# A change to a kernel

A Trainium2 kernel in Tile. Each change is traced through the code before it is run; then its result is given, and at the end why.

## The inputs

From the reference program:

~~~python
kernel_name = 'mk_gnn_preln_d1_gnn_r16_5f8bbf'
~~~

The reference program's inputs, by name, type and shape:

~~~text
x: float32 [6250, 256]
src: int32 [100000]
dst: int32 [100000]
L0_gnn_W1_self: float32 [256, 512]
L0_gnn_W1_neigh: float32 [256, 512]
L0_gnn_b1: float32 [512]
L0_gnn_W2_pool: float32 [512, 512]
L0_gnn_b2_pool: float32 [512]
L0_gnn_W2_self: float32 [512, 512]
L0_gnn_W2_neigh: float32 [512, 512]
L0_gnn_b2: float32 [512]
L0_gnn_W3_neigh: float32 [512, 512]
L0_gnn_b3: float32 [512]
L0_gnn_W4_self: float32 [512, 512]
L0_gnn_W4_neigh: float32 [512, 512]
L0_gnn_b4: float32 [512]
L0_gnn_W_fc: float32 [512, 256]
L0_gnn_b_fc: float32 [256]
~~~

## The kernel

This version passes the check below. Parts that the changes do not touch are left out, as marked.

~~~python
import math
from contextlib import ExitStack
import concourse.bass as bass
import concourse.tile as tile
from concourse import mybir
from concourse.masks import make_identity
from concourse._compat import with_exitstack
F32 = mybir.dt.float32
BF16 = mybir.dt.bfloat16
F16 = mybir.dt.float16
F8 = mybir.dt.float8e4
I32 = mybir.dt.int32
# ... lines 13 to 20 left out
G = 4
# ... lines 22 to 26 left out
EARLY = (6, 38)
MADE_AT = 64
FIRST_AT = 112
EARLY_AT = 250
def _edges_below(n, E, N):
    f = math.sqrt(min(n, N) / N)
    return E * f, Z_SIGMA * math.sqrt(E * f * (1.0 - f))
def _edges_between(lo, hi, E, N):
    p = math.sqrt(min(hi, N) / N) - math.sqrt(lo / N)
    return E * p + Z_SIGMA * math.sqrt(E * p * (1.0 - p))
# ... lines 37 to 64 left out
):
# ... lines 66 to 70 left out
    NT = (N + P - 1) // P
# ... lines 72 to 74 left out
    T = (E + P - 1) // P
# ... lines 76 to 81 left out
    EX = JR * P * P
# ... lines 83 to 111 left out
    k_of = [math.ceil(_edges_between(lo, hi, E, N) / P) for lo, hi in zip(first_of, first_of[1:])]
# ... lines 113 to 144 left out
    with tc.tile_pool(name="pads", bufs=1) as pp:
# ... lines 146 to 178 left out
    LOOKS = ((0, 13), (13, 25), (25, 37), (37, NT))
# ... lines 180 to 186 left out
    at = 0
    for g0, g1 in g_of:
        m_at.append(at)
        at += g1 - g0 + 1
# ... lines 191 to 197 left out
    def bank(pool, tag, name, shape=None, bufs=None):
        t = pool.tile([P, FH], F32, tag=one_tag.get(id(pool), tag), name=name, **({"bufs": bufs} if bufs else {}))
        if shape is None:
            return t
        n = math.prod(shape)
# ... lines 203 to 283 left out
    def build_narrow(d, keys, pool, psb, copies):
        sk, mk, r0 = keys
        work = []
        held = {}
        for v in range(WT2):
# ... lines 289 to 302 left out
            def run(v=v):
# ... lines 304 to 320 left out
                def look(n):
                    s0, s1 = LOOKS[n]
                    at = NW1 + len(LOOKS) * (d - H1) + n
                    many = pool.tile([P, 13, P], BF16, name="many", bufs=1)
                    nc.scalar.activation(many[:, : s1 - s0, :], A[:, s0:s1, :], AF.Relu,
                                         bias=less, accum_out=most[:, at : at + 1])
# ... lines 327 to 336 left out
    class Hub:
        def __init__(self, work=(), look=LOOK):
            self.look = look
            self.work, self.hot_at = [], []
            self.done = 0
# ... lines 342 to 351 left out
        def left(self):
            return len(self.work) - self.done
        def rest(self):
            at = set(self.hot_at[: self.hot])
            return [(None if i in at else w[0], w[1])
                    for i, w in enumerate(self.work) if i >= self.done]
        def advance(self, to):
            while self.done < min(to, len(self.work)):
                if self.work[self.done][0]:
                    self.passed += 1
                while self.hot < min(self.passed + self.look, len(self.hot_at)):
                    self.work[self.hot_at[self.hot]][0]()
                    self.hot += 1
                self.work[self.done][1]()
                self.done += 1
    def sums(pool, psg, table, F, srcT, keyT, jb, h, done, deep, hub, wait=0, counts=0, todo=None, rest=0,
# ... lines 368 to 374 left out
        before = hub.done
# ... lines 376 to 387 left out
        for g in range(g_of[h][0], NG):
            pg = bank(psg, "pg", "pg", (2 * F if wide else F + counts,))
            n = min(G, T - g * G)
            for k in range(n):
# ... lines 392 to 407 left out
                at = j - j0 + 1
                if at > wait:
                    hub.advance(before + math.ceil((len(hub.work) - before) * (at - wait)
# ... lines 411 to 421 left out
            for d in range(h, NT):
# ... lines 423 to 433 left out
                if g == g1:
                    todo.append(done(d, acc.pop(d)))
# ... lines 436 to 442 left out
    def dense(ss, block, rows, F, psd, done, extra=0, wide=False):
        hold = {}
        def run(s):
# ... lines 446 to 458 left out
            if s == ss[-1]:
                done(hold[0])
        return [lambda s=s: run(s) for s in ss]
    G2 = 2
    upto2 = ctx.enter_context(ExitStack())
# ... lines 464 to 466 left out
    same = ahead.tile([P, T], F32, name="samef")
# ... lines 468 to 510 left out
    layer1 = ctx.enter_context(ExitStack())
# ... lines 512 to 532 left out
    with ExitStack() as pro:
# ... lines 534 to 787 left out
        for d in range(H1, NT):
            last = d == NT - 1
            ends = (g_of[d][0] * G * P, EX if last else (g_of[d][1] + 1) * G * P,
                    offs[b_of[d][0]], EX if last else offs[b_of[d][1] + 1])
            for k in range(4):
                nc.gpsimd.memset(lim[:, k, d : d + 1], float(ends[k]))
        for g in range(NT // LG):
# ... lines 795 to 800 left out
            made.advance(part0 * (g + 1) // (NT // LG))
# ... lines 802 to 809 left out
    with ExitStack() as on:
# ... lines 811 to 868 left out
    layer1.close()
# ... lines 870 to 957 left out
    with tc.tile_pool(name="fl2c", bufs=1) as ck, ExitStack() as late:
        pst = psm = late.enter_context(tc.tile_pool(name="pst2", bufs=3, space=PSUM))
        one_tag[id(pst)] = "pw"
        psd = late.enter_context(tc.tile_pool(name="psd2", bufs=2, space=PSUM))
        psb = late.enter_context(tc.tile_pool(name="psb2", bufs=2, space=PSUM))
        psr = late.enter_context(tc.tile_pool(name="psr2", bufs=1, space=PSUM))
# ... lines 964 to 972 left out
        xmore = late.enter_context(tc.tile_pool(name="xrows2", bufs=3))
# ... lines 974 to 1014 left out
        wk = late.enter_context(tc.tile_pool(name="fl2", bufs=2))
        top = late.enter_context(ExitStack())
# ... lines 1017 to 1053 left out
                t = wk.tile([P, FH], F32, name="tot", bufs=4)
                nc.gpsimd.indirect_dma_start(
                    out=t, out_offset=None, in_=rows2[0 : run_at[b] + n_of[b], :],
                    in_offset=bass.IndirectOffsetOnAxis(ap=rows_of[b][:, d : d + 1], axis=0),
                )
                tots.append(t)
            th = wk.tile([P, 2 * KI, P], F32, name="th2", bufs=2)
            nc.scalar.dma_start(th, tab_t[d].rearrange("p (k n) -> p k n", n=P))
            return tots, th
        def done2(d):
            tots, th = totals(d)
            for _ in range(6):
                yield
            hm = tots[0]
            for t in tots[1:]:
                nc.vector.tensor_tensor(hm, hm, t, op=ALU.max)
            yield
            pt = bank(pst, "pt", "pt_hTf", (KH, P))
            for j in range(KH):
                nc.tensor.transpose(pt[:, j, :], hm[:, j * P : (j + 1) * P], ident)
            yield
            hT = wk.tile([P, KH, P], F32, name="hTf")
            nc.scalar.copy(hT, pt)
            yield
            pm = bank(psm, "pm", "pm_prf")
            for k in range(KI):
                nc.tensor.matmul(pm, th[:, k, :], usA[:, k, :], start=(k == 0), stop=False)
            yield
            for k in range(KI):
                nc.tensor.matmul(pm, th[:, KI + k, :], usB[:, k, :], start=False, stop=False)
            yield
            for c in range(KH):
                nc.tensor.matmul(pm, hT[:, c, :], un[:, c, :], start=False, stop=(c == KH - 1))
                if c == 1:
                    yield
            yield
            yield
            yield
            r3 = early_pool[0].tile([P, 3 * FH], BF16, name="r3", bufs=2 * BATCH + 1)
            hi, mid, lo = (r3[:, i * FH : (i + 1) * FH] for i in range(3))
            nc.scalar.copy(hi, pm)
            yield
            yield
            if d < H3:
                add3(d, pm)
            pr = wk.tile([P, FH], F32, name="prf")
            nc.vector.tensor_sub(pr, pm, hi)
            yield
            nc.scalar.copy(mid, pr)
            yield
            yield
            nc.vector.tensor_sub(lo, pr, mid)
            nc.sync.dma_start(tab_r[d * P : (d + 1) * P, :], r3)
            if EARLY[0] <= d < EARLY[1]:
                ready.append((d, r3))
                if len(ready) == BATCH or d == EARLY[0]:
                    early_products()
            yield
        BATCH = 4
        ready = []
        early = Hub()
        early_pool = []
        summed = []
        def take_sums():
            while summed:
                add3(*summed.pop(0))
        def early_products():
            batch = dict(ready)
            ss = sorted(batch)
            ready.clear()
            for d in range(H3):
                got = {}
                def load(d=d, got=got):
                    got[0] = early_pool[0].tile([P, BATCH, P], F8, name="ae", bufs=LOOK + 3)
                    nc.sync.dma_start(got[0][:, : len(ss), :].bitcast(BF16),
                                      tab_a[d, :, ss[0] : ss[-1] + 1, :])
                work = dense(ss, lambda s, got=got: got[0][:, s - ss[0], :],
                             lambda s: batch[s], FH, psd, lambda v, d=d: summed.append((d, v)))
                def then(w):
                    take_sums()
                    w()
                early.add([(load, work[0])] + [lambda w=w, i=i: then(w) if i == 1 else w()
# ... lines 1136 to 1141 stand in the diff
            for ds in (range(H1, H3), range(H3, H4))
        )
        hub = Hub(first + rest, 12)
        def step(put, held, st, row):
            nc.vector.scalar_tensor_tensor(put, held, st, row, op0=ALU.mult, op1=ALU.max)
        def stored(b, r0, rows):
# ... lines 1148 to 1154 stand in the diff
        for b in reversed(range(NB)):
            tb = BLOCKS[b]
            t0 = offs[b] // P
            run = psr.tile([P, FH], F32, name="run")
            for s0 in range(0, tb, G2):
                X = (xmore if at // G2 % 2 else xpool).tile([P, G2, FH], F32, name="X2")
                for k in range(G2):
                    t = t0 + s0 + k
                    nc.gpsimd.indirect_dma_start(
                        out=X[:, k, :], out_offset=None, in_=tab_p,
                        in_offset=bass.IndirectOffsetOnAxis(ap=srcI[:, t : t + 1], axis=0),
                    )
                    row, st = X[:, k, :], same[:, t : t + 1]
                    if s0 + G2 >= tb:
                        step(row, X[:, 0, :] if k else run, st, row)
                        if k:
                            stored(b, s0 // 2, X)
                    elif k == 0 and s0:
                        step(run, run, st, row)
                    elif k:
                        held = run if s0 else X[:, 0, :]
                        if s0 == 0:
                            step(run, held, st, row)
                        step(X[:, 0, :], row, st, held)
                        if s0:
                            step(run, run, st, row)
                        stored(b, s0 // 2, X[:, :1, :])
                    at += 1
                    if at > 8:
                        next(steps, None)
                        if todo and next(todo[0], 0) == 0:
                            todo.pop(0)
                    if at == MADE_AT:
                        for _ in steps:
                            pass
                        top.close()
                        early_pool.append(
                            top.enter_context(tc.tile_pool(name="early3", bufs=1)))
                    if at <= EARLY_AT:
                        hub.advance(math.ceil(len(first) * max(0, at - 16) / (EARLY_AT - 16)))
# ... lines 1195 to 1205 stand in the diff
                        if next(g, 0) == 0:
                            now.remove(g)
            end = carry(b, X[:, 1, :])
            next(end)
            ends.append(end)
            last_b = b
        for _ in end:
            pass
        tiles += [d for d in reversed(range(NT)) if b_of[d][0] == 0]
        while tiles or now:
            if tiles and len(now) < 2:
                now.append(done2(tiles.pop(0)))
            for g in list(now):
                if next(g, 0) == 0:
                    now.remove(g)
        for f in copies:
# ... lines 1222 to 1227 stand in the diff
    upto2.close()
    def stream(pool, chunks):
        got = {}
        where = {(d, s): i for i, (d, s0, s1) in enumerate(chunks) for s in range(s0, s1)}
        def load(i):
            if i >= len(chunks):
                return
            d, s0, s1 = chunks[i]
            got[i] = pool.tile([P, 7, P], F8, name="ac", bufs=5)
            t = got[i][:, : s1 - s0, :]
            nc.scalar.dma_start(t.bitcast(BF16), tab_a[d, :, s0:s1, :])
        for i in range(4):
            load(i)
        def block(d, s):
            i = where[d, s]
            if s == chunks[i][1]:
                load(i + 4)
            return got[i][:, s - chunks[i][1], :]
        return block
    def resident(pool, table, F, s0, s1):
        zt = pool.tile([P, s1 - s0, 3 * F], BF16, name=f"zt{s0}", bufs=1)
        nc.sync.dma_start(zt, table[s0 * P : s1 * P, :].rearrange("(c p) f -> p c f", p=P))
        return {s: zt[:, s - s0, :] for s in range(s0, s1)}
    with ExitStack() as on:
        psd = on.enter_context(tc.tile_pool(name="psd3", bufs=2, space=PSUM))
        psg = on.enter_context(tc.tile_pool(name="psg3", bufs=3, space=PSUM))
        psm = on.enter_context(tc.tile_pool(name="psm3", bufs=2, space=PSUM))
        zk = on.enter_context(tc.tile_pool(name="fz4", bufs=1))
        Z4 = {}
        z4_kept = ((13, 20), (20, 27), (27, 34), (34, 41), (41, 45))
        z4_late = ((0, 7), (7, 13), (45, NT))
        for s0, s1 in z4_kept:
            zt = zk.tile([P, s1 - s0, 3 * FO], BF16, name=f"zt{s0}", bufs=1)
            Z4.update({s: zt[:, s - s0, :] for s in range(s0, s1)})
        with tc.tile_pool(name="fl3", bufs=2) as wk:
            def done3(d, acc):
                q = wk.tile([P, FH], F32, name="q", bufs=2)
                if d < H3:
                    nc.vector.tensor_add(q, acc, acc3[d])
                    nc.vector.scalar_tensor_tensor(q, q, rgcn[:, d : d + 1], qrow,
                                                   op0=ALU.mult, op1=ALU.add)
                else:
                    if d in Z3:
                        z = Z3[d]
                    else:
                        z = wk.tile([P, 3 * FH], BF16, name="zown", bufs=2)
                        nc.sync.dma_start(z, tab_r[d * P : (d + 1) * P, :])
                        yield 1
                        yield 1
                        yield 1
                    own = bank(psm, "pm", "pm_own")
                    for part in range(3):
                        nc.tensor.matmul(own, ident_b, z[:, part * FH : (part + 1) * FH],
                                         start=(part == 0), stop=(part == 2))
                    yield 1
                    nc.vector.tensor_add(acc, acc, own)
                    nc.vector.scalar_tensor_tensor(q, acc, rgcn[:, d : d + 1], qrow,
                                                   op0=ALU.mult, op1=ALU.add)
                q3 = Z4[d] if d in Z4 else wk.tile([P, 3 * FO], BF16, name="q3")
                parts(q[:, FO:], FO, q3)
                nc.sync.dma_start(tab_s[d * P : (d + 1) * P, :], q3)
                nc.sync.dma_start(xq[d * P : (d + 1) * P, :], q[:, :FO])
                yield 1
            late = ((EARLY[1], 44), (44, NT), (0, EARLY[0]))
            Z3 = {}
            for s0, s1 in late:
                Z3.update(resident(wk, tab_r, FH, s0, s1))
            block = stream(wk, [(d, s0, s1) for d in range(H3) for s0, s1 in late])
            todo = []
            work = []
            for d in range(H3):
                work += dense([s for s0, s1 in late for s in range(s0, s1)], lambda s, d=d: block(d, s), lambda s: Z3[s], FH, psd,
                              lambda acc, d=d: todo.append(done3(d, acc)))
            sums(wk, psg, tab_r, FH, srcE, keyE, jb, H3, done3, 11, Hub(work), wait=14, todo=todo)
        settle(zk, on.enter_context(tc.tile_pool(name="flp", bufs=1, space=PSUM)))
        with tc.tile_pool(name="fl4", bufs=2) as wk:
            def done4(d, acc):
                n = P if d < NFULL else NREM
                xr = wk.tile([P, FI], F32, name="xr4", bufs=3)
                nc.scalar.dma_start(xr[:n, :], x[d * P : d * P + n, :])
# ... lines 1308 to 1332 left out
            hub.advance(2 * nk)
# ... lines 1334 to 1338 left out
def general_path(
    ctx: ExitStack,
# ... lines 1341 to 1360 left out
):
# ... lines 1362 to 1366 left out
    NT = (N + P - 1) // P
    NFULL = N // P
    NREM = N - NFULL * P
    T = (E + P - 1) // P
# ... lines 1371 to 1403 left out
    before = const.tile([P, P], F32, name="before")
    nc.vector.tensor_scalar(before, diff, 0.0, None, op0=ALU.is_gt)
# ... lines 1406 to 1409 left out
    same = const.tile([P, T], F32, name="same")
# ... lines 1411 to 1418 left out
    with tc.tile_pool(name="edges", bufs=1) as ep:
# ... lines 1420 to 1449 left out
        with tc.tile_pool(name="sort", bufs=1) as sp:
# ... lines 1451 to 1517 left out
    with tc.tile_pool(name="cm", bufs=1) as cp:
# ... lines 1519 to 1560 left out
    gather1 = ctx.enter_context(ExitStack())
    x1p = gather1.enter_context(tc.tile_pool(name="x1", bufs=4))
    hpool = gather1.enter_context(tc.tile_pool(name="hp", bufs=2))
    with tc.tile_pool(name="ln", bufs=3) as lp:
# ... lines 1565 to 1625 left out
    def carry(last, run, F, op):
        with tc.tile_pool(name="carry", bufs=1) as cp:
# ... lines 1628 to 1659 left out
    def total(pool, run, i, F, bufs=6):
        t = pool.tile([P, F], F32, name="tot", bufs=bufs)
# ... lines 1662 to 1676 left out
    def self_part():
        with tc.tile_pool(name="self", bufs=2) as sp:
# ... lines 1679 to 1697 left out
    def weight_products():
        with tc.tile_pool(name="wt", bufs=1) as wp:
# ... lines 1700 to 1760 left out
    def node_rows():
        with tc.tile_pool(name="nr", bufs=1) as np_:
# ... lines 1763 to 1804 left out
    gather1.close()
    node_rows()
    with tc.tile_pool(name="l1", bufs=2) as wk:
# ... lines 1808 to 1832 left out
    with tc.tile_pool(name="x2", bufs=6) as xp:
        aggregate(xp, tab_hp, run_h, FH, 2, ALU.max)
    with tc.tile_pool(name="l2", bufs=2) as wk:
# ... lines 1836 to 1844 left out
    with tc.tile_pool(name="x3", bufs=6) as xp:
        aggregate(xp, tab_pr, run_h, FH, 2, ALU.add)
    with tc.tile_pool(name="l3", bufs=3) as wk:
# ... lines 1848 to 1858 left out
    with tc.tile_pool(name="x4", bufs=6) as xp:
        aggregate(xp, tab_q, run_i, FO, 4, ALU.add)
    with tc.tile_pool(name="l4", bufs=3) as wk:
# ... lines 1862 to 1894 left out
~~~

## The check

Each version is built for the chip and then run in the instruction-level simulator with its race detector on. The run must end, and the outputs must be finite and agree with the reference within bounds. A version can fail by a data race, a semaphore race, a deadlock, NaN or inf, wrong values, a read of memory that it has not written, or a refusal by the build. The simulator fills memory that was never written with NaN and refuses most reads of bytes that still belong to an earlier tile. Tile gives a tile its slot at its first write; tiles of one tag take their slots in the order in which the code first writes them, while other ready work may be reordered; a deadlock over slots is found when the kernel is built.

## Change 1, to the kernel above

~~~diff
--- before.py
+++ after.py
@@ -1136,6 +1136,8 @@
                                                for i, w in enumerate(work[1:])])
         todo = [chains(), node_rows(wk, psm)]
         steps = products2(wpool)
+        in_order = late.enter_context(ExitStack())
+        in_order.enter_context(tc.manual_schedule(engines={mybir.EngineType.DVE, mybir.EngineType.Activation, mybir.EngineType.PE, mybir.EngineType.Pool, mybir.EngineType.SP}))
         copies = []
         first, rest = (
             [w for d in ds for w in build_narrow(d, (skR, mkR, RB1), wk, psb, copies)]
@@ -1148,7 +1150,7 @@
             n = rows.shape[1]
             nc.sync.dma_start(
                 runs[b][r0 * P : (r0 + n) * P, :].rearrange("(g p) f -> p g f", p=P), rows)
-        tiles, begun2 = [], 0
+        tiles, begun2, begun_at = [], 0, 0
         ends = []
         now = []
         at = 0
@@ -1195,11 +1197,13 @@
                     else:
                         hub.advance(len(first) + math.ceil(
                             len(rest) * (at - EARLY_AT) / (T - 100 - EARLY_AT)))
-                    early.advance(early.done + math.ceil(early.left() / 40))
+                    early.advance(early.done + math.ceil(early.left() / 32))
                     if s0 + k > 2 and ends and next(ends[0], 0) == 0:
                         ends.pop(0)
                         tiles += [d for d in reversed(range(NT)) if b_of[d][0] == last_b]
-                    if tiles and not ends and begun2 < NT * (at - FIRST_AT) / (T - 20 - FIRST_AT):
+                    if (tiles and not ends and at >= begun_at + 11
+                            and begun2 < NT * (at - FIRST_AT) / (T - 20 - FIRST_AT)):
+                        begun_at = at
                         now.append(done2(tiles.pop(0)))
                         begun2 += 1
                     for g in list(now):
@@ -1222,6 +1226,7 @@
             f()
         early.advance(len(early.work))
         take_sums()
+        in_order.close()
         nc.vector.tensor_scalar(most[:, :NW1], most[:, :NW1], less, None, op0=ALU.add)
         nc.vector.tensor_reduce(bad[:, 3:4], most, AX.X, ALU.max)
         nc.vector.tensor_scalar(bad[:, 3:4], bad[:, 3:4], 0.0, None, op0=ALU.is_gt)
~~~

### Trace

1. The hunks in order.
- Hunk 1 enters `tc.manual_schedule(engines={DVE, Activation, PE, Pool, SP})` on a new `in_order` stack inside `late`. No buffer changes, but the order in which work is written becomes binding on five queues.
- Hunk 2 adds the Python integer `begun_at`.
- Hunk 3 changes the rate of `early` from `left/40` to `left/32` per trip, and requires 11 trips between starts of `done2`. Tags touched in time: `tot`(4), `th2`(2), `pw`(3 banks), `hTf`(2), `prf`(2), `r3`(9), `ae`, and the tag of `psd` (2 banks).
- Hunk 4 closes `in_order` after `take_sums()`.

2. Scope and names. `begun_at` is set to 0 before the loop and to `at` at each start, so it is bound before `at >= begun_at + 11`. `steps`, `todo` and the hub work are generators or closures, so most of their instructions are traced inside the ordered region. `in_order` enters `late` after `top`; `top.close()` at trip 64 closes an independent stack. A second unwinding of `in_order` by `late` finds it empty. The builder's treatment of a pool opened inside the region is not printed.

3. What can newly fail? With fixed order, a first write that waits for a slot blocks everything later on its queue. If the last reader of the old tile is behind it and no other slot of the tag can come free, the build finds a deadlock. Each tag therefore needs the old readers of one slot written first, or reachable without the blocked queue.

4. Length of `done2`. Yields: six, then max, transposes, `hT`, matmuls A, matmuls B, `c == 1`, three, two after `hi`, one after `prf`, two after `mid`, one final: 21. It ends on resume 22. A tile begun at trip a ends at a+21; the next begins at a+11, the third at a+22. At most two are alive.

5. Small tags in the main loop. `tot` is read until resume 8 and `th2` until resume 11 (a+10), so both are finished before a+11. `pt` lives resumes 8 to 9, `pm` 10 to 18 (a+9 to a+17); the next tile's `pt` comes at a+18. Three `pw` banks cover this. `hTf` and `prf` have two slots for two tiles. Closed.

6. `psd`, two banks. Each batch has four `s`. After the last, `summed` holds a bank; the next `d` takes the other bank at work[0], and `i == 1` of `work[1:]`, which is work[2], calls `take_sums()` first. The following `d` then finds the first bank read. EARLY is 32 tiles, eight full batches of `BATCH = 4`, so work[2] always exists. Closed by `then(w) if i == 1`.

7. `r3`, nine slots. Could ACT's `nc.scalar.copy(hi, pm)` wait for PE products written later? Tile 10, counted from a batch's tile 1, reuses the slot of one of that batch's four tiles. Batch readiness is resume 22 of tile 4; the reuse is resume 16 of tile 10: at spacing 11, about 66-6 = 60 trips. Let W be one batch's products. Decay over 44 trips at 1/32 leaves at most about 0.25, so the queue peaks at most near 1.33W. In 44 trips 1.0W goes, leaving at most 0.33W of the old batch; 16 more trips on 1.33W remove at least about 0.52W. The old batch is finished first. At 1/40 the margin is close to nothing (0.50W against about 0.49W), so the new divisor supports the new spacing.

8. The tail loop does not advance `early`. Two tiles run one resume apart, so the second's `hi` precedes the first's `mid` on ACT; two free `r3` slots are needed. One unfinished batch holds four, leaving five. Two unfinished batches would leave one and lock. `EARLY[0]` is 6; if block 0's tiles are those below 6, early tiles end before the tail and the older batch drains. `BLOCKS` and `H3` are left out, so this is not fully closed.

9. Other tail tags: `tot` may block Pool, but the first tile's max and transposes are written before the second's and need nothing later from Pool. `pw`: within a trip the older tile's `hT` copy precedes the younger's `pt`, then two `pm` live. Closed.

10. `run` has one bank. The last step of a block reads it into `row`; the next block first writes it at its k=1, after that read. X tiles are stored on SP before their reuse; `next(end)` follows at once, though the body of `carry` is left out.

11. `ae` has LOOK+3 slots against LOOK loads ahead, in `advance` order: closed. `build_narrow`, `node_rows` and `products2` bodies are left out.

12. Data and arithmetic: no operand changes, and the products keep their FIFO order in `early`, so values and PSUM groups stand. The only ranked fault is a slot deadlock, with `r3` in the tail the riskiest access; the rate `left()/32` with the 11-trip spacing closes the main-loop case. The forecast is a pass, with a deadlock as the remaining risk.

Verdict before the run: it passes the check (chance of passing: 69 in 100).

### Result

The version passed the check.

## Why change 1 passed

A near version deadlocked:

~~~text
DeadlockException: Deadlock detected!
Tile th2_20701 (needed by I-20702, InstDMACopy from kernel.py::1061) is waiting for a slot of tag 'th2' (without tag= or offset=, a tile's tag is its name) of pool 'fl2' (bufs=2); all of that tag's slots are held by th2_20674, th2_20690.
Tile tot_20697 (needed by I-20700, InstDMACopy from kernel.py::1055) is waiting for a slot of tag 'tot' (without tag= or offset=, a tile's tag is its name) of pool 'fl2' (bufs=4); all of that tag's slots are held by tot_20666, tot_20670, tot_20682, tot_20686.
If the tiles on a line above must be live at the same time, raise bufs= for their tag or give some of them another tag.
[cut]
~~~

From that version to this one:

~~~diff
--- before.py
+++ after.py
@@ -1151,5 +1151,5 @@
             nc.sync.dma_start(
                 runs[b][r0 * P : (r0 + n) * P, :].rearrange("(g p) f -> p g f", p=P), rows)
-        tiles, begun2 = [], 0
+        tiles, begun2, begun_at = [], 0, 0
         ends = []
         now = []
@@ -1198,9 +1198,11 @@
                         hub.advance(len(first) + math.ceil(
                             len(rest) * (at - EARLY_AT) / (T - 100 - EARLY_AT)))
-                    early.advance(early.done + math.ceil(early.left() / 40))
+                    early.advance(early.done + math.ceil(early.left() / 32))
                     if s0 + k > 2 and ends and next(ends[0], 0) == 0:
                         ends.pop(0)
                         tiles += [d for d in reversed(range(NT)) if b_of[d][0] == last_b]
-                    if tiles and not ends and begun2 < NT * (at - FIRST_AT) / (T - 20 - FIRST_AT):
+                    if (tiles and not ends and at >= begun_at + 11
+                            and begun2 < NT * (at - FIRST_AT) / (T - 20 - FIRST_AT)):
+                        begun_at = at
                         now.append(done2(tiles.pop(0)))
                         begun2 += 1
~~~

Hunk 1's `tc.manual_schedule(engines={...})` fixes the order of five queues, so a first write waiting for a slot must not stand ahead of that slot's last reader, unless that reader is reachable without the blocked queue. The place most exposed is `totals(d)`: the gather into `tot` (bufs=4) on Pool and `nc.scalar.dma_start(th, ...)` into `th2` (bufs=2) on Activation.

The near version has no spacing. `begun2 < NT * (at - FIRST_AT) / ...` is only a ceiling, so when `tiles += [...]` delivers a block's tiles late, a `done2` can start on each trip. Its message fits: two `th2` and four `tot` tiles are held, numbered 20666 to 20690, and the next tile's `tot_20697` and `th2_20701` wait. Likely cycle: the blocked gather holds back Pool's next `X2` gathers, the DVE steps on them wait, and the held tiles' `max` and transposes are written behind those steps.

With `at >= begun_at + 11`, a tile begun at trip a last reads `tot` in resume 8 (a+7) and `th2` in resume 11 (a+10), both written before trip a+11. Tail starts are limited by `len(now) < 2`.

The kernel before change 1 started tiles unspaced too; there no fixed order was imposed, so ready work could be reordered past the blocked gather. The slot rule is in the message and the check. What `/ 32` alone contributes is not run.

On a chip. No chip run of this version is shown, and a pass in the simulator leaves that open.

The trace in hindsight. Step 5 decided it: `tot` and `th2` have their last readers before a+11, the two tags that the printed part of the near version's message names.

Step 7 is false in "Batch readiness is resume 22 of tile 4": `ready.append` and `early_products()` stand before the final `yield`, so it is resume 21. The reuse is then 61 trips later, not 60, with 17 trips on 1.33W, about 0.55W (at 1/40, about 0.52W against 0.49W); its conclusion stands.

Step 8's "Two tiles run one resume apart" holds only if `now` is empty, or its tile has only just begun or has one resume left, when the tail starts. Tiles left over from the main loop keep their distance, so the step describes the worst case.

Step 10's "The last step of a block reads it" is inexact: the k=0 step of the last pair reads `run`, and the k=1 step reads `X[:, 0, :]`. The read still precedes the next block's first write.

Step 12 ranked `r3` riskiest; the printed part of the message names `tot` and `th2`, and step 5 never says that unspaced starts exhaust them.

The pass settles step 8's open tail for this build. Steps 10 and 11 leaned on left-out `carry`, `build_narrow`, `node_rows` and `products2`; step 8 on `BLOCKS` and `H3`.

To carry over. When a change fixes queue order around interleaved generators, count for each tag how many can be between first write and last read at once, and check that the start condition spaces them, not merely caps their total.
